# A change to a kernel

A Trainium2 kernel in raw Bass. Each change is traced through the code before it is run; then its result is given, and at the end why.

## The inputs

From the reference program:

~~~python
kernel_name = 'mk_gnn_resnorm_d2_gnn_r32_349ee1'
~~~

The reference program's inputs, by name, type and shape:

~~~text
x: float32 [3125, 16]
src: int32 [103125]
dst: int32 [103125]
edge_attr_16: float32 [103125, 16]
L0_gnn_W_tp: float32 [16, 16, 16]
L0_gnn_weight: float32 [16, 16]
L0_gnn_bias: float32 [16]
L1_gnn_kernel: float32 [16, 256]
L1_gnn_bias: float32 [256]
~~~

## The kernel

This version passes the check below. Parts that the changes do not touch are left out, as marked.

~~~python
import concourse.bass as bass
from concourse import mybir
from contextlib import ExitStack
def bass_gnn_resnorm_two_layers(
    nc: bass.Bass,
    x: bass.AP,
    src: bass.AP,
    dst: bass.AP,
    edge_T: bass.AP,
    tp_T: bass.AP,
    weight_T: bass.AP,
    bias0: bass.AP,
# ... lines 13 to 15 left out
):
    BF16 = mybir.dt.bfloat16
    F32, F16, I32, I16 = mybir.dt.float32, mybir.dt.float16, mybir.dt.int32, mybir.dt.int16
# ... lines 19 to 21 left out
    N, C = x.shape
    E = src.shape[0]
    P = 125
    PF = 128
    T = 25
    BE = P * T
    NB = E // BE
    U = 3
    NJ = NB // U
    CHUNKS = [4, 4, 4, 4, 3, 3, 3]
    START = [sum(CHUNKS[:k]) for k in range(len(CHUNKS))]
    NK = len(CHUNKS)
    CM = max(CHUNKS)
    WIN = 128
    LO = 8
    HI = 392
# ... lines 38 to 44 stand in the diff
    R = 3 * C
    EXP, ONE = 0x7F800000, 1 << 23
    TOP = (127 + 14 + 127) * ONE
    X1S = float(2 ** 12)
    MSGX = 23
    dst16_d = nc.dram_tensor("dst16_scratch", [NB, BE], I16, kind="Internal").ap()
    w0_d = nc.dram_tensor("window_scratch", [2, NB], F32, kind="Internal").ap()
    xtab_d = [nc.dram_tensor(f"node_parts{l}", [NP * S, 2 * C], F16, kind="Internal").ap() for l in range(2)]
    ef_d = nc.dram_tensor("edge_parts", [R, E], BF16, kind="Internal").ap()
    ctx = ExitStack()
    with ctx:
        def sb(name, shape, dt):
            return ctx.enter_context(nc.sbuf_tensor(name, shape, dt))
        def sem(name):
            return ctx.enter_context(nc.semaphore(name))
        w0s = sb("w0s", [NB, 2], F32)
        w0b = sb("w0b", [WIN, 2, NB], F32)
        span = sb("span", [WIN, NB], F32)
        spanmax = sb("spanmax", [1, 1], F32)
        npass = sb("npass", [1, 4], I32)
        pcol = sb("pcol", [128, 1], F32)
# ... lines 66 to 72 stand in the diff
        widx = [sb(f"widx{l}", [WIN, NB], I32) for l in range(2)]
        widx_cur = sb("widx_cur", [WIN, U], I32)
        win = sb("win", [WIN, U, 2 * C], F16)
# ... lines 76 to 97 stand in the diff
        kst = sb("kst", [2 * R + 2, C * C], F16)
        kf = sb("kf", [2 * R + 2, C * C], F32)
        kh = sb("kh", [2 * R + 2, C * C], F16)
        kl = sb("kl", [2 * R + 2, C * C], F16)
        kw = sb("kw", [2 * R + 2, 2], F32)
        efr = sb("efr", [P, U, EW], F32)
# ... lines 104 to 106 left out
        xn = sb("xn", [NP, S, C], F32)
        y = sb("y", [NP, S, C], F32)
        yd = sb("yd", [NP, S, C], F32)
        yq = sb("yq", [NP, S, C], F32)
# ... lines 111 to 113 left out
        wtp = sb("wtp", [C, C, C], F32)
        wtr = (hoh[0:C, :, :, :].rearrange("p a b c -> p (a b c)")[:, 0:2 * C * LO * C].bitcast(F32)
               .rearrange("p (u l v) -> p u l v", u=C, l=LO))
        wtt = sb("wtt", [C, C], F32)
        wrep = sb("wrep", [128, C * C], F32)
        wblk = work[:, LO * C * C:2 * LO * C * C].rearrange("p (l n) -> p l n", l=LO)
        b0 = sb("b0", [NP, C], F32)
# ... lines 121 to 132 left out
        ps = ctx.enter_context(nc.psum_tensor("ps", [128, 8, 512], F32))
        acc = ps[:, 0, 0:HI]
        G_SPLIT = 16
        s_in, s_dst, s_wts = sem("s_in"), sem("s_dst"), sem("s_wts")
        s_w0, s_wb, s_d16 = sem("s_w0"), sem("s_wb"), sem("s_d16")
        s_minmax, s_cast = sem("s_minmax"), sem("s_cast")
        s_pool = sem("s_pool")
        s_gp = sem("s_gp")
# ... lines 141 to 146 left out
        s_wt, s_wrep = sem("s_wt"), sem("s_wrep")
        s_wblk = sem("s_wblk")
# ... lines 149 to 152 left out
        s_sp_waits, s_pool_waits = sem("s_sp_waits"), sem("s_pool_waits")
        class Layer:
            def __init__(self, l):
                def slots(name):
                    return [sem(f"{name}{l}_{i}") for i in range(U)]
# ... lines 158 to 166 left out
                self.hi_ready = sem(f"hi_ready{l}")
                self.e_high, self.e_mid = sem(f"e_high{l}"), sem(f"e_mid{l}")
                self.e_rest, self.e_split = sem(f"e_rest{l}"), sem(f"e_split{l}")
                self.e_max = sem(f"e_max{l}")
                self.mask_ready = sem(f"mask_ready{l}")
                self.gathered = sem(f"gathered{l}")
# ... lines 173 to 186 stand in the diff
                self.acc_ready = sem(f"acc_ready{l}")
        L = [Layer(0), Layer(1)]
        def block_done(b):
            return b + (1 + U)
        def slot_free(b):
            return b + 1
        def chunk_done(q):
            return q + (1 + CR)
        def ring_free(q):
            return q + (1 + CR - NK)
        def banks_free(q):
# ... lines 198 to 211 stand in the diff
                first(r)
                each_block(eng, r, step)
        block = ctx.enter_context(nc.Block())
        @block.sync
        def _(sp):
            sp.dma_start(dst32, dst.rearrange("(b e) -> b e", b=NB)).then_inc(s_dst, 16)
            sp.wait_ge(s_pool, 1)
# ... lines 219 to 239 stand in the diff
            sp.wait_ge(s_d16, 16)
            sp.wait_ge(s_ready, 1)
            def loads(z, b, n, u, i):
                sp.wait_ge(z.woh_ready, slot_free(n))
                sp.sem_inc(s_sp_waits, 1)
                sp.dma_start(dstb[:, i, :], dst16_d[bass.ds(b, 1), :].broadcast_to([WIN, BE])
                             ).then_inc(z.dst_in[i], 16)
                sp.wait_ge(z.hi_ready, slot_free(n))
# ... lines 248 to 254 stand in the diff
                sp.wait_ge(z.e_max, slot_free(n))
                sp.sem_inc(s_sp_waits, 1)
                sp.dma_start(efr[:, i, :], edge_T.rearrange("c e -> (c e)").rearrange("(b p n) -> b p n", b=NB, p=P)
                             [bass.ds(b, 1), :, :].rearrange("o p n -> (o p) n")).then_inc(z.ef_in[i], 16)
            over_passes(sp, lambda r: None, loads0)
            sp.wait_ge(s_ef, 1)
# ... lines 261 to 267 stand in the diff
                for g in range(2):
                    sp.dma_start(est[R * g:R * (g + 1), i, 0:BE], ef_d[:, bass.ds(b * BE, BE)]
                                 ).then_inc(L[1].edge_in[i], 16)
            over_passes(sp, lambda r: None, loads1)
# ... lines 272 to 278 left out
        def _(pool):
            nc.gpsimd.memset(xn[:], 0.0)
# ... lines 281 to 287 stand in the diff
            nc.gpsimd.memset(zeros[:], 0.0).then_inc(s_gp, 1)
            pool.wait_ge(s_gp, 1)
            nc.gpsimd.affine_select(out=ident[:], in_=ident[:], compare_op=ALU.not_equal, fill=1.0, base=0,
                                    pattern=[[-1, 128]], channel_multiplier=1)
            nc.gpsimd.affine_select(out=lo_of_p[:], in_=lo_of_p[:], compare_op=ALU.is_ge, fill=0.0, base=0,
                                    pattern=[[-C, LO]], channel_multiplier=1).then_inc(s_gp, 1)
            nc.gpsimd.affine_select(out=kw[:, 0:1], in_=kw[:, 0:1], compare_op=ALU.is_ge, fill=0.0, base=R - 1,
                                    pattern=[[0, 1]], channel_multiplier=-1).then_inc(s_gp, 1)
            pool.wait_ge(s_gp, 3)
            nc.gpsimd.affine_select(out=lo_of_p[:], in_=lo_of_p[:], compare_op=ALU.is_ge, fill=0.0, base=C - 1,
# ... lines 298 to 307 stand in the diff
                pool.sem_inc(s_pool_waits, 1)
                nc.gpsimd.tensor_copy(widx_cur[:, i:i + 1], widx[z.l][:, bass.ds(b, 1)]).then_inc(z.idx_cur, 1)
                pool.wait_ge(z.idx_cur, n + 1)
                pool.sem_inc(s_pool_waits, 1)
                nc.gpsimd.indirect_dma_start(
                    out=win[:, i, :], out_offset=None, in_=xtab_d[z.l],
                    in_offset=bass.IndirectOffsetOnAxis(ap=widx_cur[:, i:i + 1].bitcast(U32), axis=0),
                ).then_inc(z.win_in[i], 16)
            def move(z, r):
                nc.gpsimd.tensor_scalar(widxf[z.l][:], widxf[z.l][:], float(WIN), float(N - 1), ALU.add, ALU.min
                                        ).then_inc(z.idx_next, 1)
                pool.wait_ge(z.idx_next, r * 2 + 1)
                pool.sem_inc(s_pool_waits, 1)
                nc.gpsimd.tensor_copy(widx[z.l][:], widxf[z.l][:]).then_inc(z.idx_next, 1)
                pool.wait_ge(z.idx_next, r * 2 + 2)
                pool.sem_inc(s_pool_waits, 1)
            def split_edges(z, b, n, u, i):
                pool.wait_ge(z.ef_in[i], u * 16 + 16)
                pool.sem_inc(s_pool_waits, 1)
                nc.gpsimd.tensor_copy(eparts[:, 0, :], efr[:, i, :]).then_inc(z.e_high, 1)
                pool.wait_ge(z.e_high, n + 1)
                pool.sem_inc(s_pool_waits, 1)
                nc.gpsimd.tensor_tensor(er1[:], efr[:, i, :], eparts[:, 0, :], ALU.subtract).then_inc(z.e_rest, 1)
                pool.wait_ge(z.e_rest, n + 1)
                pool.sem_inc(s_pool_waits, 1)
                nc.gpsimd.tensor_copy(eparts[:, 1, :], er1[:]).then_inc(z.e_mid, 1)
                pool.wait_ge(z.e_mid, n + 1)
                pool.sem_inc(s_pool_waits, 1)
                nc.gpsimd.tensor_tensor(eparts[:, 2, :], er1[:], eparts[:, 1, :], ALU.subtract).then_inc(z.e_split, 1)
                pool.wait_ge(z.e_split, block_done(n))
                pool.sem_inc(s_pool_waits, 1)
# ... lines 339 to 400 stand in the diff
            pool.wait_ge(s_em, 1)
            nc.gpsimd.partition_all_reduce(emx[:, 1:2], emx[:, 0:1], 128, ABSMAX).then_inc(s_ema, 1)
            pool.wait_ge(s_xtab, 32)
            layer(L[1])
        @block.scalar
        def _(act):
            act.wait_ge(s_dst, 16)
            nc.scalar.copy(dst16, dst32).then_inc(s_cast, 1)
            act.wait_ge(s_wrep, 1)
            nc.scalar.copy(wrep[:], ps[:, 2, 0:C * C]).then_inc(s_wrep, 1)
            act.wait_ge(s_ready, 1)
            def copy_gathered(z, n, i):
                act.wait_ge(z.gathered, block_done(n))
                if z.l == 0:
                    act.wait_ge(z.v_ready, blocks_chunks_free(n))
                    nc.scalar.copy(gparts[:, i, :, :].rearrange("p t c -> p (t c)"),
                                   ps[0:P, 1:3, :].rearrange("p a n -> p (a n)")[:, 0:T * 2 * C]).then_inc(z.g_copied, 1)
                else:
                    act.wait_ge(z.prod_ready, blocks_chunks_free(n))
                    nc.scalar.activation(gsum[:, i, :, :], ps[0:P, 1, 0:T * C].rearrange("p (t c) -> p t c", t=T),
                                         ACT.Copy, scale=mscf[0:P, 0:1]).then_inc(z.g_copied, 1)
            def distances(z, n, q, k, i, c):
                if k == 0:
                    act.wait_ge(z.hi_ready, block_done(n))
                act.wait_ge(z.hoh_act, banks_free(q))
                for a in range(ACT_TILES[z.l][k]):
                    t = START[k] + a
                    ins = nc.scalar.activation(habs[:, c, a, :], iota_hi[:], ACT.Abs, bias=nhi8[:, i, t:t + 1])
                ins.then_inc(z.abs_ready, 1)
            def one_hots(z, q, k, c):
                m = ACT_TILES[z.l][k]
                act.wait_ge(z.abs_ready, q + 1)
# ... lines 433 to 444 stand in the diff
                act.sem_inc(z.mh_ready, CR)
                if z.l:
# ... lines 447 to 466 stand in the diff
            act.wait_ge(L[0].acc_ready, 1)
            nc.scalar.activation(accs[:], acc, ACT.Copy, scale=invf[:, 0:1]).then_inc(s_accs, 1)
            act.wait_ge(s_var, 1)
            nc.scalar.sqrt(st[:, 2, :], st[:, 1, :]).then_inc(s_std, 1)
            layer(L[1])
            act.wait_ge(L[1].acc_ready, 1)
# ... lines 473 to 476 left out
        def _(dve):
            chain = [0]
            def link(ins):
                chain[0] += 1
                ins.then_inc(s_dv, 1)
                dve.wait_ge(s_dv, chain[0])
# ... lines 483 to 489 stand in the diff
            dve.wait_ge(s_in, 11 * 16)
            nc.vector.tensor_reduce(mx[0:NP, 0:1], xn[:].rearrange("p s c -> p (s c)"), AX.X, ALU.max,
# ... lines 492 to 497 stand in the diff
            link(nc.vector.tensor_scalar(scl[:], mxe[:], -1.0, float(TOP), ALU.mult, ALU.add))
            def split(values, scale):
                link(nc.vector.tensor_scalar(yd[:], values[:], scale, None, ALU.mult))
                link(nc.vector.tensor_copy(xpart[:, :, 0, :], yd[:]))
                nc.vector.tensor_tensor(xpart[:, :, 1, :], yd[:], xpart[:, :, 0, :], ALU.subtract
                                        ).then_inc(s_xpart, 1)
            split(xn, scf[0:NP, 0:1])
            dve.wait_ge(s_wb, 16)
            dve.wait_ge(s_pool, 2)
            for l in range(2):
                nc.vector.tensor_scalar(wnode[l][:], w0b[:, 0, :], pcol[:, 0:1], None, ALU.add)
                link(nc.vector.tensor_scalar(widxf[l][:], w0b[:, 0, :], pcol[:, 0:1], float(N - 1), ALU.add, ALU.min))
                nc.vector.tensor_copy(widx[l][:], widxf[l][:])
            link(nc.vector.tensor_tensor(span[:], w0b[:, 1, :], w0b[:, 0, :], ALU.subtract))
# ... lines 512 to 514 left out
            nc.vector.tensor_scalar(npass[:, 0:1], npass[:, 2:3], 1.0, None, ALU.add).then_inc(s_ready, 1)
            dve.wait_ge(s_ready, 1)
            link(nc.vector.tensor_scalar(kf[:], kf[:], scf[0:2 * R + 2, 1:2], None, ALU.mult))
            link(nc.vector.tensor_copy(kh[:], kf[:]))
            link(nc.vector.tensor_tensor(kl[:], kf[:], kh[:], ALU.subtract))
# ... lines 520 to 525 stand in the diff
                nc.vector.tensor_scalar(woh[:, i, 0:BE], dstb[:, i, :], wnode[z.l][:, bass.ds(b, 1)], None, ALU.is_equal
                                        ).then_inc(z.woh_ready, 1)
# ... lines 528 to 541 stand in the diff
                nc.vector.tensor_reduce(em[:, bass.ds(b, 1)], efr[:, i, :], AX.X, ALU.max, apply_absolute_value=True
# ... lines 543 to 560 stand in the diff
                    dve.wait_ge(z.g_copied, block_done(n))
                dve.wait_ge(z.b_ready, chunk_done(q))
                dve.wait_ge(z.half_ready, ring_free(q))
                t, m = START[k], CHUNKS[k]
                nc.vector.tensor_tensor(
                    prod[:, k, 0:m, :, :],
# ... lines 567 to 579 stand in the diff
                dve.sem_inc(z.mask_ready, U)
# ... lines 581 to 594 stand in the diff
                        if k == 0:
                            dve.wait_ge(z.mask_ready, block_done(n))
# ... lines 597 to 623 stand in the diff
                    each_block(dve, r, step)
                    nc.vector.tensor_scalar(wnode[z.l][:], wnode[z.l][:], float(WIN), None, ALU.add).then_inc(z.moved, 1)
                    dve.wait_ge(z.moved, r + 1)
            def layer_norm(res, which):
                link(nc.vector.tensor_reduce(st[:, 0, :], y[:], AX.X, ALU.add))
                link(nc.vector.tensor_scalar(st[:, 0, :], st[:, 0, :], 1.0 / C, None, ALU.mult))
                link(nc.vector.tensor_tensor(yd[:], y[:], st[:, 0, :].unsqueeze(2).broadcast_to([NP, S, C]), ALU.subtract))
                link(nc.vector.tensor_tensor(yq[:], yd[:], yd[:], ALU.mult))
                link(nc.vector.tensor_reduce(st[:, 1, :], yq[:], AX.X, ALU.add))
                nc.vector.tensor_scalar(st[:, 1, :], st[:, 1, :], 1.0 / C, 1e-5, ALU.mult, ALU.add).then_inc(s_var, 1)
# ... lines 634 to 637 left out
            dve.wait_ge(L[0].e_max, U + 1)
            link(nc.vector.tensor_reduce(emx[0:P, 0:1], em[:], AX.X, ALU.max))
            nc.vector.tensor_scalar(emx[:, 0:1], emx[:, 0:1], 1.0, None, ALU.max).then_inc(s_em, 1)
            for a in range(A):
                dve.wait_ge(s_q, a + 1)
                for h in range(4):
                    ins = nc.vector.tensor_tensor(
# ... lines 645 to 647 left out
                ins.then_inc(s_qd, 1)
# ... lines 649 to 659 left out
            dve.sem_inc(s_msc, 1)
# ... lines 661 to 670 left out
        def _(pe):
            pe.wait_ge(s_wt, 1)
            for u in range(C):
                ins = nc.tensor.matmul(ps[:, 2, u * C:(u + 1) * C], wtr[:, u, :, :].rearrange("w l v -> w (l v)"),
                                       wtt[:], start=True, stop=True)
            ins.then_inc(s_wrep, 1)
            pe.wait_ge(s_ready, 1)
            def gather(z, n, u, i):
                pe.wait_ge(z.woh_ready, block_done(n))
                pe.wait_ge(z.win_in[i], u * 16 + 16)
                pe.wait_ge(z.g_copied, n + U)
                for t in range(T):
                    edges = woh[:, i, t * P:t * P + PF]
                    if z.l == 0:
                        bank, at = (1, t) if t < G_SPLIT else (2, t - G_SPLIT)
                        ins = nc.tensor.matmul(ps[:, bank, at * 2 * C:(at + 1) * 2 * C], edges, win[:, i, :],
                                               start=True, stop=True)
                    else:
                        for g in range(2):
                            ins = nc.tensor.matmul(ps[:, 1, t * C:(t + 1) * C], edges, win[:, i, g * C:(g + 1) * C],
                                                   start=(g == 0), stop=(g == 1))
                ins.then_inc(z.gathered, 1)
            def edge_matrices(z, n, u, q, k, i, c):
                if k == 0:
                    pe.wait_ge(z.edge_in[i], u * 32 + 32)
                pe.wait_ge(z.prod_ready, banks_free(q))
                for a in range(CHUNKS[k]):
                    t = START[k] + a
# ... lines 699 to 707 stand in the diff
                                               skip_group_check=True)
                ins.then_inc(z.scattered, 1)
            def layer(z):
                pe.sem_inc(z.gathered, U)
                pe.sem_inc(z.scattered, CR)
                pe.sem_inc(z.b_ready, CR)
                nc.tensor.matmul(acc, zeros[:, 0:128], zeros[:, 0:HI], start=True, stop=False, skip_group_check=True)
# ... lines 715 to 734 stand in the diff
            layer(L[0])
            pe.wait_ge(s_accs, 1)
            pe.wait_ge(s_wblk, 1)
            for a in range(A):
                if a:
                    pe.wait_ge(s_qd, a)
                for h in range(4):
                    ins = nc.tensor.matmul(ps[0:NP, 2 + h, :], accs[:, a:HI:A],
                                           wblk.rearrange("p l n -> p (l n)")[:, h * 512:(h + 1) * 512],
                                           start=True, stop=True)
                ins.then_inc(s_q, 1)
# ... lines 746 to 748 left out
            for a in range(A):
                nc.tensor.transpose(ps[0:NP, 2 + a, 0:128], accs[:, a:HI:A], ident[:]).then_inc(s_q, 1)
# ... lines 751 to 777 left out
~~~

## The check

Each version is built for the chip and then run in the instruction-level simulator with its race detector on. The run must end, and the outputs must be finite and agree with the reference within bounds. A version can fail by a data race, a semaphore race, a deadlock, NaN or inf, wrong values, a read of memory that it has not written, or a refusal by the build. The simulator fills memory that was never written with NaN and refuses most reads of bytes that still belong to an earlier tile.

## Change 1, to the kernel above

~~~diff
--- before.py
+++ after.py
@@ -38,7 +38,10 @@
     S = 32
     NP = HI * LO // S
     A = S // LO
-    ACT_TILES = [[2, 1, 2, 1, 2, 1, 1], [3, 2, 3, 3, 2, 2, 2]]
+    ACT_TILES = [[2, 1, 2, 1, 1, 1, 1], [3, 2, 3, 3, 2, 2, 2]]
+    POOL_SUMS = [0, 3]
+    DVE_SUMS = [k for k in range(NK) if k not in POOL_SUMS]
+    POOL_CHUNK = NK - 1
     CR = U * NK
     assert NB * BE == E and NB % U == 0 and (U * NK) % 3 == 0 and NP * S == HI * LO >= N
     EW = BE * C // P
@@ -66,7 +69,7 @@
         ident = sb("ident", [128, 128], F32)
         lo_of_p = sb("lo_of_p", [128, LO], F32)
         iota_hi = sb("iota_hi", [P, HI], F16)
-        iota_lo = sb("iota_lo", [P, 2 * LO], I32)
+        iota_lo = sb("iota_lo", [P, 2 * LO, 2], I16)
         zeros = sb("zeros", [P, 512], F16)
         wnode = [sb(f"wnode{l}", [WIN, NB], F32) for l in range(2)]
         widxf = [sb(f"widxf{l}", [WIN, NB], F32) for l in range(2)]
@@ -76,22 +79,23 @@
         dstb = sb("dstb", [WIN, U, BE], I16)
         woh = sb("woh", [WIN, U, BE + PF - P], F16)
         srcr = sb("srcr", [P, U, T], I32)
-        lor = sb("lor", [P, U, T], I32)
+        lor = sb("lor", [P, U, T, 2], I16)
         hi8 = sb("hi8", [P, U, T], F32)
         nhi8 = sb("nhi8", [P, U, T], F32)
-        lomask = sb("lomask", [P, U, T, 2 * LO], F16)
+        lomask = sb("lomask", [P, U, T, 2 * LO, 2], F16)
         gparts = sb("gparts", [P, U, T, 2 * C], F16)
         gsum = gparts[:].bitcast(F32)
         hoh = sb("hoh", [P, NK, CM, HI], F16)
         habs = sb("habs", [P, 3, max(map(max, ACT_TILES)), HI], F32)
         vst = sb("vst", [P, NK, CM, 2, LO * C], F16)
-        PROD, HALF = NK * CM * C * C, CM * C * C // 2
+        PROD, HALF = NK * CM * C * C, 3 * CM * C * C // 2
         work = sb("work", [128, PROD + HALF + NK * CM * C * C // 4], F32)
         prod = work[0:P, 0:PROD].rearrange("p (s t i j) -> p s t i j", s=NK, t=CM, i=C)
-        half = work[0:P, PROD:PROD + HALF].rearrange("p (t i j) -> p t i j", t=CM, i=C)
+        half = work[0:P, PROD:PROD + HALF].rearrange("p (s t i j) -> p s t i j", s=3, t=CM, i=C)
         quart = work[0:P, PROD + HALF:].rearrange("p (s t i j) -> p s t i j", s=NK, t=CM, i=C)
+        eighth = sb("eighth", [P, CM, C, 2], F32)
         msg = sb("msg", [P, NK, CM, C], F32)
-        mpart = sb("mpart", [P, NK, 2, CM, C], F16)
+        mpart = sb("mpart", [P, NK, CM, 2, C], F16)
         est = sb("est", [2 * R + 2, U, BE + PF - P], BF16)
         dstw = est[0:NB, :, :].rearrange("p u n -> p (u n)")
         dst32, dst16 = dstw[:, 0:2 * BE].bitcast(I32), dstw[:, 2 * BE:3 * BE].bitcast(I16)
@@ -173,14 +177,16 @@
                 self.g_copied = sem(f"g_copied{l}")
                 self.abs_ready = sem(f"abs_ready{l}")
                 self.hoh_act = sem(f"hoh_act{l}")
+                self.hoh_pool = sem(f"hoh_pool{l}")
                 self.v_ready = sem(f"v_ready{l}")
                 self.scattered = sem(f"scattered{l}")
                 self.b_ready = sem(f"b_ready{l}")
                 self.prod_ready = sem(f"prod_ready{l}")
                 self.half_ready = sem(f"half_ready{l}")
                 self.quart_ready = sem(f"quart_ready{l}")
-                self.m_scaled = sem(f"m_scaled{l}")
-                self.msg_ready = sem(f"msg_ready{l}")
+                self.eighth_ready = sem(f"eighth_ready{l}")
+                self.msg_pool = sem(f"msg_pool{l}")
+                self.msg_dve = sem(f"msg_dve{l}")
                 self.mh_ready = sem(f"mh_ready{l}")
                 self.ml_ready = sem(f"ml_ready{l}")
                 self.moved = sem(f"moved{l}")
@@ -198,14 +204,18 @@
             return q + (1 + CR - 3)
         def blocks_chunks_free(b):
             return b * NK + NK
+        def among_done(n, k, some):
+            return n * len(some) + (some.index(k) + 1 + len(some))
+        def among_free(n, k, some):
+            return n * len(some) + (some.index(k) + 1)
         def passes(eng):
             return eng.value_load(npass[0:1, 0:1], min_val=1, max_val=(N + WIN - 1) // WIN)
         def each_block(eng, r, step):
             with eng.Fori(0, NJ - 1) as j:
                 for i in range(U):
-                    step(j * U + i, r * NB + j * U + i, r * NJ + j, i, False)
+                    step(j * U + i, r * NB + j * U + i, r * NJ + j, i, U)
             for i in range(U):
-                step((NJ - 1) * U + i, r * NB + (NJ - 1) * U + i, r * NJ + (NJ - 1), i, i == U - 1)
+                step((NJ - 1) * U + i, r * NB + (NJ - 1) * U + i, r * NJ + (NJ - 1), i, U - 1 - i)
         def over_passes(eng, first, step):
             n = passes(eng)
             with eng.Fori(0, n) as r:
@@ -219,21 +229,21 @@
             sp.dma_start(xn[0:96, :, :], x[0:96 * S, :].rearrange("(p s) c -> p s c", s=S)).then_inc(s_in, 16)
             sp.dma_start(xn[96:97, :, :], x[96 * S:97 * S, :].rearrange("(p s) c -> p s c", s=S)).then_inc(s_in, 16)
             sp.dma_start(xn[97:98, 0:N - 97 * S, :], x[97 * S:N, :].rearrange("(p s) c -> p s c", p=1)).then_inc(s_in, 16)
+            sp.dma_start(wtp[:], tp_T).then_inc(s_wts, 16)
+            sp.dma_start(wtt[:], weight_T).then_inc(s_wts, 16)
+            sp.dma_start(b0[:], bias0.rearrange("(p n) -> p n", p=1).broadcast_to([NP, C])).then_inc(s_wts, 16)
             for g in range(6):
                 sp.dma_start(kf[g * C:(g + 1) * C, :], kern).then_inc(s_in, 16)
             for g in range(2):
                 sp.dma_start(kf[2 * R + g:2 * R + g + 1, :], bias1.rearrange("(p n) -> p n", p=1)).then_inc(s_in, 16)
+            sp.wait_ge(s_cast, 1)
+            sp.dma_start(dst16_d, dst16).then_inc(s_d16, 16)
             sp.wait_ge(s_minmax, 1)
             sp.dma_start(w0_d.rearrange("k b -> b k"), w0s[:], allow_slow_non_contiguous=True).then_inc(s_w0, 16)
             sp.wait_ge(s_w0, 16)
             sp.dma_start(w0b[:].rearrange("p k b -> p (k b)"),
                          w0_d.rearrange("k b -> (k b)").rearrange("(o n) -> o n", o=1).broadcast_to([WIN, 2 * NB])
                          ).then_inc(s_wb, 16)
-            sp.wait_ge(s_cast, 1)
-            sp.dma_start(dst16_d, dst16).then_inc(s_d16, 16)
-            sp.dma_start(wtp[:], tp_T).then_inc(s_wts, 16)
-            sp.dma_start(wtt[:], weight_T).then_inc(s_wts, 16)
-            sp.dma_start(b0[:], bias0.rearrange("(p n) -> p n", p=1).broadcast_to([NP, C])).then_inc(s_wts, 16)
             sp.wait_ge(s_xpart, 1)
             sp.dma_start(xtab_d[0].rearrange("(p s) c -> p (s c)", s=S),
                          xpart[:].rearrange("p s k c -> p (s k c)")).then_inc(s_xtab, 16)
@@ -248,7 +258,7 @@
                 sp.sem_inc(s_sp_waits, 1)
                 sp.dma_start(srcr[:, i, :], src.rearrange("(b p t) -> b p t", b=NB, p=P)[bass.ds(b, 1), :, :]
                              .rearrange("o p t -> (o p) t")).then_inc(z.src_in[i], 16)
-            def loads0(b, n, u, i, last):
+            def loads0(b, n, u, i, left):
                 z = L[0]
                 loads(z, b, n, u, i)
                 sp.wait_ge(z.e_split, slot_free(n))
@@ -261,7 +271,7 @@
             sp.wait_ge(s_xpart, 2)
             sp.dma_start(xtab_d[1].rearrange("(p s) c -> p (s c)", s=S),
                          xpart[:].rearrange("p s k c -> p (s k c)")).then_inc(s_xtab, 16)
-            def loads1(b, n, u, i, last):
+            def loads1(b, n, u, i, left):
                 loads(L[1], b, n, u, i)
                 sp.wait_ge(L[1].b_ready, blocks_chunks_free(n))
                 sp.sem_inc(s_sp_waits, 1)
@@ -281,7 +291,7 @@
             nc.gpsimd.memset(kf[:], 0.0).then_inc(s_pool, 1)
             nc.gpsimd.iota(pcol[:], [[0, 1]], base=0, channel_multiplier=1, allow_small_or_imprecise_dtypes=True)
             nc.gpsimd.iota(iota_hi[:], [[LO, HI]], base=0, channel_multiplier=0, allow_small_or_imprecise_dtypes=True)
-            nc.gpsimd.iota(iota_lo[:], [[1, LO], [0, 2]], base=0, channel_multiplier=0)
+            nc.gpsimd.iota(iota_lo[:].rearrange("p (g l) w -> p g l w", g=2), [[0, 2], [1, LO], [0, 2]], base=0, channel_multiplier=0)
             nc.gpsimd.memset(ident[:], 0.0)
             nc.gpsimd.memset(lo_of_p[:], 1.0)
             nc.gpsimd.memset(kw[:], 1.0)
@@ -298,10 +308,12 @@
                                     pattern=[[C, LO]], channel_multiplier=-1)
             nc.gpsimd.affine_select(out=kw[:, 0:1], in_=kw[:, 0:1], compare_op=ALU.not_equal, fill=1.0, base=-2 * R,
                                     pattern=[[0, 1]], channel_multiplier=1).then_inc(s_pool, 1)
+            pool.wait_ge(s_pool, 2)
+            nc.gpsimd.memset(est[2 * R:2 * R + 2, :, :].rearrange("p u n -> p (u n)").bitcast(I32), 0x3F803F80
+                             ).then_inc(s_gp, 1)
+            pool.wait_ge(s_gp, 4)
             pool.wait_ge(s_mx, 1)
             nc.gpsimd.partition_all_reduce(mxa[:], mx[:], 128, ABSMAX).then_inc(s_mxa, 1)
-            pool.wait_ge(s_wts, 48)
-            nc.gpsimd.tensor_copy(wtr, wtp[:].unsqueeze(2).broadcast_to([C, C, LO, C])).then_inc(s_wt, 1)
             pool.wait_ge(s_ready, 1)
             def window(z, b, n, u, i):
                 pool.wait_ge(z.gathered, slot_free(n))
@@ -339,62 +351,102 @@
                 nc.gpsimd.dma_start(
                     ef_d.rearrange("(k c) e -> k (c e)", k=3).rearrange("k (b p n) -> b p k n", b=NB, p=P)
                     [bass.ds(b, 1), :, :, :].rearrange("o p k n -> (o p) k n"), eparts[:]).then_inc(z.ef_out[i], 16)
+            def one_hot(z, n, i):
+                k = POOL_CHUNK
+                a, t = CHUNKS[k] - 1, START[k] + CHUNKS[k] - 1
+                pool.wait_ge(z.hi_ready, block_done(n))
+                pool.wait_ge(z.scattered, ring_free(n * NK + k))
+                pool.sem_inc(s_pool_waits, 1)
+                nc.gpsimd.tensor_scalar(hoh[:, k, a, :], iota_hi[:], hi8[:, i, t:t + 1], None, ALU.is_equal
+                                        ).then_inc(z.hoh_pool, 1)
             def halves(q, k, c):
-                z = L[1]
-                n = CHUNKS[k]
+                z, m = L[1], CHUNKS[k]
                 pool.wait_ge(z.prod_ready, chunk_done(q))
-                pool.wait_ge(z.quart_ready, q + CR)
-                pool.sem_inc(s_pool_waits, 1)
-                nc.gpsimd.tensor_tensor(half[:, 0:n, :, :], prod[:, k, 0:n, :, 0:C // 2],
-                                        prod[:, k, 0:n, :, C // 2:C], ALU.add).then_inc(z.half_ready, 1)
+                pool.wait_ge(z.quart_ready, banks_free(q))
+                pool.sem_inc(s_pool_waits, 1)
+                nc.gpsimd.tensor_tensor(half[:, c, 0:m, :, :], prod[:, k, 0:m, :, 0:C // 2],
+                                        prod[:, k, 0:m, :, C // 2:C], ALU.add).then_inc(z.half_ready, 1)
+            def quarters(n, q, k, c):
+                z, m = L[1], CHUNKS[k]
                 pool.wait_ge(z.half_ready, chunk_done(q))
-                pool.wait_ge(z.msg_ready, ring_free(q))
-                pool.sem_inc(s_pool_waits, 1)
-                nc.gpsimd.tensor_tensor(quart[:, k, 0:n, :, :], half[:, 0:n, :, 0:C // 4],
-                                        half[:, 0:n, :, C // 4:C // 2], ALU.add).then_inc(z.quart_ready, 1)
+                if k in POOL_SUMS:
+                    pool.wait_ge(z.eighth_ready, among_free(n, k, POOL_SUMS))
+                else:
+                    pool.wait_ge(z.msg_dve, among_free(n, k, DVE_SUMS))
+                pool.sem_inc(s_pool_waits, 1)
+                nc.gpsimd.tensor_tensor(quart[:, k, 0:m, :, :], half[:, c, 0:m, :, 0:C // 4],
+                                        half[:, c, 0:m, :, C // 4:C // 2], ALU.add).then_inc(z.quart_ready, 1)
+            def eighths(n, q, k):
+                z, m = L[1], CHUNKS[k]
+                pool.wait_ge(z.quart_ready, chunk_done(q))
+                pool.wait_ge(z.msg_pool, among_done(n, k, POOL_SUMS) - 1)
+                pool.sem_inc(s_pool_waits, 1)
+                nc.gpsimd.tensor_tensor(eighth[:, 0:m, :, :], quart[:, k, 0:m, :, 0:2], quart[:, k, 0:m, :, 2:4],
+                                        ALU.add).then_inc(z.eighth_ready, 1)
+            def messages(n, q, k):
+                z, m = L[1], CHUNKS[k]
+                pool.wait_ge(z.eighth_ready, among_done(n, k, POOL_SUMS))
+                pool.wait_ge(z.ml_ready, ring_free(q))
+                pool.sem_inc(s_pool_waits, 1)
+                nc.gpsimd.tensor_tensor(msg[:, k, 0:m, :], eighth[:, 0:m, :, 0], eighth[:, 0:m, :, 1],
+                                        ALU.add).then_inc(z.msg_pool, 1)
             def lows(q, k, c):
                 z = L[1]
                 n = CHUNKS[k]
                 pool.wait_ge(z.mh_ready, chunk_done(q))
                 pool.wait_ge(z.v_ready, ring_free(q))
                 pool.sem_inc(s_pool_waits, 1)
-                nc.gpsimd.tensor_tensor(mpart[:, k, 1, 0:n, :], msg[:, k, 0:n, :], mpart[:, k, 0, 0:n, :],
+                nc.gpsimd.tensor_tensor(mpart[:, k, 0:n, 1, :], msg[:, k, 0:n, :], mpart[:, k, 0:n, 0, :],
                                         ALU.subtract).then_inc(z.ml_ready, 1)
             def layer(z):
-                def step(b, n, u, i, last):
+                def step(b, n, u, i, left):
                     if not z.l:
                         split_edges(z, b, n, u, i)
-                    if not last:
-                        u1, i1 = (u + 1 if i == U - 1 else u), (i + 1) % U
-                        window(z, b + 1, n + 1, u1, i1)
+                        one_hot(z, n, i)
+                    if left >= 2:
+                        window(z, b + 2, n + 2, (u + 1 if i else u), (i + 2) % U)
                     if z.l:
                         for k in range(NK):
                             q, c = n * NK + k, (i * NK + k) % 3
-                            if k + 2 < NK or not last:
-                                halves(q + 2, (k + 2) % NK, (c + 2) % 3)
-                            if k + 1 < NK or not last:
+                            n2, k2 = n + (k + 2) // NK, (k + 2) % NK
+                            if k + 2 < NK or left:
+                                quarters(n2, q + 2, k2, (c + 2) % 3)
+                            if k + 3 < NK or left:
+                                halves(q + 3, (k + 3) % NK, c)
+                            if k2 in POOL_SUMS and (k + 2 < NK or left):
+                                eighths(n2, q + 2, k2)
+                            if k + 1 < NK or left:
                                 lows(q + 1, (k + 1) % NK, (c + 1) % 3)
+                            if k2 in POOL_SUMS and (k + 2 < NK or left):
+                                messages(n2, q + 2, k2)
                     else:
                         pool.wait_ge(z.ef_out[i], u * 16 + 16)
                         pool.sem_inc(s_pool_waits, 1)
                 pool.sem_inc(z.e_split, U)
+                pool.sem_inc(z.hoh_pool, U)
                 pool.sem_inc(z.half_ready, CR)
                 pool.sem_inc(z.quart_ready, CR)
                 pool.sem_inc(z.ml_ready, CR)
+                pool.sem_inc(z.eighth_ready, len(POOL_SUMS))
+                pool.sem_inc(z.msg_pool, len(POOL_SUMS))
                 n = passes(pool)
                 with pool.Fori(0, n) as r:
                     window(z, 0, r * NB, r * NJ, 0)
+                    window(z, 1, r * NB + 1, r * NJ, 1)
                     if z.l:
                         q = r * NB * NK
                         halves(q, 0, 0)
                         halves(q + 1, 1, 1)
+                        for k in range(2):
+                            quarters(r * NB, q + k, k, k)
+                            if k in POOL_SUMS:
+                                eighths(r * NB, q + k, k)
+                                messages(r * NB, q + k, k)
+                        halves(q + 2, 2, 2)
                         lows(q, 0, 0)
                     each_block(pool, r, step)
                     move(z, r)
-            pool.wait_ge(s_wrep, 2)
-            for lo in range(LO):
-                ins = nc.gpsimd.tensor_scalar(wblk[:, lo, :], wrep[:], lo_of_p[:, lo:lo + 1], None, ALU.mult)
-            ins.then_inc(s_wblk, 1)
+            pool.wait_ge(s_wrep, 1)
             pool.wait_ge(s_xtab, 16)
             layer(L[0])
             pool.sem_inc(s_ef, 1)
@@ -433,12 +485,14 @@
                 act.wait_ge(z.scattered, ring_free(q))
                 nc.scalar.activation(hoh[:, k, 0:m, :], habs[:, c, 0:m, :], ACT.Relu, bias=1.0, scale=-1.0
                                      ).then_inc(z.hoh_act, 1)
-            def highs(q, k, c):
-                z = L[1]
-                n = CHUNKS[k]
-                act.wait_ge(z.msg_ready, chunk_done(q))
+            def highs(n, q, k):
+                z, m = L[1], CHUNKS[k]
+                if k in POOL_SUMS:
+                    act.wait_ge(z.msg_pool, among_done(n, k, POOL_SUMS))
+                else:
+                    act.wait_ge(z.msg_dve, among_done(n, k, DVE_SUMS))
                 act.wait_ge(z.v_ready, ring_free(q))
-                nc.scalar.copy(mpart[:, k, 0, 0:n, :], msg[:, k, 0:n, :]).then_inc(z.mh_ready, 1)
+                nc.scalar.copy(mpart[:, k, 0:m, 0, :], msg[:, k, 0:m, :]).then_inc(z.mh_ready, 1)
             def layer(z):
                 act.sem_inc(z.g_copied, U)
                 act.sem_inc(z.hoh_act, CR)
@@ -447,20 +501,23 @@
                     act.wait_ge(s_msc, 1)
                 def first(r):
                     copy_gathered(z, r * NB, 0)
-                    distances(z, r * NB, r * NB * NK, 0, 0, 0)
+                    for k in range(2):
+                        distances(z, r * NB, r * NB * NK + k, k, 0, k)
+                    one_hots(z, r * NB * NK, 0, 0)
                     if z.l:
-                        highs(r * NB * NK, 0, 0)
-                def step(b, n, u, i, last):
+                        highs(r * NB, r * NB * NK, 0)
+                def step(b, n, u, i, left):
                     for k in range(NK):
                         q, c = n * NK + k, (i * NK + k) % 3
-                        if k + 1 < NK:
-                            distances(z, n, q + 1, k + 1, i, (c + 1) % 3)
-                        elif not last:
-                            distances(z, n + 1, q + 1, 0, (i + 1) % U, (c + 1) % 3)
-                        one_hots(z, q, k, c)
-                        if z.l and (k + 1 < NK or not last):
-                            highs(q + 1, (k + 1) % NK, (c + 1) % 3)
-                        if k == 4 and not last:
+                        if k + 2 < NK:
+                            distances(z, n, q + 2, k + 2, i, (c + 2) % 3)
+                        elif left:
+                            distances(z, n + 1, q + 2, k + 2 - NK, (i + 1) % U, (c + 2) % 3)
+                        if k + 1 < NK or left:
+                            one_hots(z, q + 1, (k + 1) % NK, (c + 1) % 3)
+                        if z.l and (k + 1 < NK or left):
+                            highs(n + (k + 1) // NK, q + 1, (k + 1) % NK)
+                        if k == 2 and left:
                             copy_gathered(z, n + 1, (i + 1) % U)
                 over_passes(act, first, step)
             layer(L[0])
@@ -483,7 +540,6 @@
             dve.wait_ge(s_dst, 16)
             nc.vector.tensor_reduce(w0s[:, 0:1], dst32, AX.X, ALU.min)
             nc.vector.tensor_reduce(w0s[:, 1:2], dst32, AX.X, ALU.max).then_inc(s_minmax, 1)
-            nc.vector.memset(est[2 * R:2 * R + 2, :, :], 1.0)
             nc.vector.memset(woh[:, :, BE:], 0.0)
             nc.vector.memset(emx[:], 1.0)
             link(nc.vector.memset(mx[:], 1e-20))
@@ -492,6 +548,8 @@
                                     apply_absolute_value=True)
             link(nc.vector.tensor_reduce(mx[0:2 * R + 2, 1:2], kf[:], AX.X, ALU.max, apply_absolute_value=True))
             nc.vector.tensor_scalar(mx[:], mx[:], 1e-20, None, ALU.max).then_inc(s_mx, 1)
+            dve.wait_ge(s_wts, 48)
+            nc.vector.tensor_copy(wtr, wtp[:].unsqueeze(2).broadcast_to([C, C, LO, C])).then_inc(s_wt, 1)
             dve.wait_ge(s_mxa, 1)
             link(nc.vector.tensor_single_scalar(mxe[:], mxa[:].bitcast(I32), EXP, ALU.bitwise_and))
             nc.vector.tensor_scalar(inv[:], mxe[:], -float(14 * ONE), None, ALU.add)
@@ -520,6 +578,10 @@
             link(nc.vector.tensor_scalar(kw[:, 1:2], kw[:, 0:1], -1.0, 1.0, ALU.mult, ALU.add))
             link(nc.vector.tensor_scalar(kl[:], kl[:], kw[:, 1:2], None, ALU.mult))
             link(nc.vector.scalar_tensor_tensor(kst[:], kh[:], kw[:, 0:1], kl[:], ALU.mult, ALU.add))
+            dve.wait_ge(s_wrep, 2)
+            for lo in range(LO):
+                ins = nc.vector.tensor_scalar(wblk[:, lo, :], wrep[:], lo_of_p[:, lo:lo + 1], None, ALU.mult)
+            ins.then_inc(s_wblk, 1)
             def window_one_hot(z, b, n, u, i):
                 dve.wait_ge(z.dst_in[i], u * 16 + 16)
                 dve.wait_ge(z.gathered, slot_free(n))
@@ -528,14 +590,19 @@
             def split_src(z, n, u, i):
                 dve.wait_ge(z.src_in[i], u * 16 + 16)
                 dve.wait_ge(z.hoh_act, blocks_chunks_free(n))
-                nc.vector.tensor_single_scalar(lor[:, i, :], srcr[:, i, :], LO - 1, ALU.bitwise_and
+                if not z.l:
+                    dve.wait_ge(z.hoh_pool, slot_free(n))
+                nodes = srcr[:, i, :].bitcast(I16)[:, 0:2 * T:2]
+                nc.vector.tensor_single_scalar(lor[:, i, :, :], nodes.unsqueeze(2).broadcast_to([P, T, 2]), LO - 1,
+                                               ALU.bitwise_and
                                                ).then_inc(z.lo_ready, 1)
                 dve.wait_ge(z.lo_ready, n + 1)
-                nc.vector.tensor_tensor(hi8[:, i, :], srcr[:, i, :], lor[:, i, :], ALU.subtract)
-                nc.vector.tensor_tensor(nhi8[:, i, :], lor[:, i, :], srcr[:, i, :], ALU.subtract
+                nc.vector.tensor_tensor(hi8[:, i, :], nodes, lor[:, i, :, 0], ALU.subtract)
+                nc.vector.tensor_tensor(nhi8[:, i, :], lor[:, i, :, 0], nodes, ALU.subtract
                                         ).then_inc(z.hi_ready, 1)
-                nc.vector.tensor_tensor(lomask[:, i, :, :], lor[:, i, :].unsqueeze(2).broadcast_to([P, T, 2 * LO]),
-                                        iota_lo[:].unsqueeze(1).broadcast_to([P, T, 2 * LO]), ALU.is_equal
+                nc.vector.tensor_tensor(lomask[:, i, :, :, :],
+                                        lor[:, i, :, :].unsqueeze(2).broadcast_to([P, T, 2 * LO, 2]),
+                                        iota_lo[:].unsqueeze(1).broadcast_to([P, T, 2 * LO, 2]), ALU.is_equal
                                         ).then_inc(z.mask_ready, 1)
             def largest_edge(z, b, n, u, i):
                 dve.wait_ge(z.ef_in[i], u * 16 + 16)
@@ -543,18 +610,17 @@
                                         ).then_inc(z.e_max, 1)
             def one_hots(z, q, k, i, c):
                 dve.wait_ge(z.scattered, ring_free(q))
-                for a in range(ACT_TILES[z.l][k], CHUNKS[k]):
+                for a in range(ACT_TILES[z.l][k], CHUNKS[k] - (not z.l and k == POOL_CHUNK)):
                     t = START[k] + a
                     nc.vector.tensor_scalar(hoh[:, k, a, :], iota_hi[:], hi8[:, i, t:t + 1], None, ALU.is_equal)
             def spread(z, k, i, c, parts):
                 t, n = START[k], CHUNKS[k]
-                mask = (lomask[:, i, t:t + n, :].rearrange("p t (l w) -> p t l w", w=2).unsqueeze(3)
-                        .broadcast_to([P, n, LO, C // 2, 2]))
-                for g in range(2):
-                    part = parts[g].rearrange("p t (c w) -> p t c w", w=2).unsqueeze(2).broadcast_to([P, n, LO, C // 2, 2])
-                    ins = nc.vector.tensor_tensor(
-                        vst[:, k, 0:n, g, :].rearrange("p t (l c w) -> p t l c w", l=LO, w=2), part, mask, ALU.mult)
-                ins.then_inc(z.v_ready, 1)
+                mask = (lomask[:, i, t:t + n, :, :].rearrange("p t (g l) w -> p (t g) l w", g=2).unsqueeze(3)
+                        .broadcast_to([P, 2 * n, LO, C // 2, 2]))
+                nc.vector.tensor_tensor(
+                    vst[:, k, 0:n, :, :].rearrange("p t g (l c w) -> p (t g) l c w", l=LO, w=2),
+                    parts.rearrange("p t (g c w) -> p (t g) c w", g=2, w=2).unsqueeze(2)
+                    .broadcast_to([P, 2 * n, LO, C // 2, 2]), mask, ALU.mult).then_inc(z.v_ready, 1)
             def products(n, q, k, i, c):
                 z = L[1]
                 if k == 0:
@@ -567,13 +633,12 @@
                     ps[0:P, 2 + 2 * c:4 + 2 * c, :].rearrange("p a n -> p (a n)")[:, 0:m * C * C]
                     .rearrange("p (t i j) -> p t i j", t=m, i=C),
                     gsum[:, i, t:t + m, :].unsqueeze(2).broadcast_to([P, m, C, C]), ALU.mult).then_inc(z.prod_ready, 1)
-            def messages(q, k, c):
-                z = L[1]
-                m = CHUNKS[k]
+            def messages(n, q, k):
+                z, m = L[1], CHUNKS[k]
                 dve.wait_ge(z.quart_ready, chunk_done(q))
                 dve.wait_ge(z.ml_ready, ring_free(q))
                 nc.vector.tensor_reduce(msg[:, k, 0:m, :], quart[:, k, 0:m, :, :], AX.X, ALU.add
-                                        ).then_inc(z.msg_ready, 1)
+                                        ).then_inc(z.msg_dve, 1)
             def layer(z):
                 dve.sem_inc(z.woh_ready, U)
                 dve.sem_inc(z.hi_ready, U)
@@ -581,14 +646,14 @@
                 dve.sem_inc(z.e_max, U)
                 dve.sem_inc(z.v_ready, CR)
                 dve.sem_inc(z.prod_ready, CR)
-                dve.sem_inc(z.msg_ready, CR)
-                def step(b, n, u, i, last):
+                dve.sem_inc(z.msg_dve, len(DVE_SUMS))
+                def step(b, n, u, i, left):
                     u1, i1 = (u + 1 if i == U - 1 else u), (i + 1) % U
                     for k in range(NK):
                         q, c = n * NK + k, (i * NK + k) % 3
-                        if k == 1 and not last:
+                        if k == 0 and left:
                             window_one_hot(z, b + 1, n + 1, u1, i1)
-                        if k == 3 and not last:
+                        if k == 3 and left:
                             split_src(z, n + 1, u1, i1)
                         if k == 5 and not z.l:
                             largest_edge(z, b, n, u, i)
@@ -597,27 +662,28 @@
                             if z.l == 0:
                                 dve.wait_ge(z.g_copied, block_done(n))
                         if z.l:
-                            if k + 2 < NK:
-                                products(n, q + 2, k + 2, i, (c + 2) % 3)
-                            elif not last:
-                                products(n + 1, q + 2, k + 2 - NK, i1, (c + 2) % 3)
+                            if k + 3 < NK:
+                                products(n, q + 3, k + 3, i, c)
+                            elif left:
+                                products(n + 1, q + 3, k + 3 - NK, i1, c)
                             one_hots(z, q, k, i, c)
-                            if k + 1 < NK or not last:
-                                messages(q + 1, (k + 1) % NK, (c + 1) % 3)
+                            if (k + 1) % NK in DVE_SUMS and (k + 1 < NK or left):
+                                messages(n + (k + 1) // NK, q + 1, (k + 1) % NK)
                             dve.wait_ge(z.ml_ready, chunk_done(q))
-                            spread(z, k, i, c, [mpart[:, k, g, 0:CHUNKS[k], :] for g in range(2)])
+                            spread(z, k, i, c, mpart[:, k, 0:CHUNKS[k], :, :].rearrange("p t g c -> p t (g c)"))
                         else:
                             one_hots(z, q, k, i, c)
                             t = START[k]
-                            spread(z, k, i, c, [gparts[:, i, t:t + CHUNKS[k], g * C:(g + 1) * C] for g in range(2)])
+                            spread(z, k, i, c, gparts[:, i, t:t + CHUNKS[k], :])
                 def first(r):
                     n = r * NB
                     window_one_hot(z, 0, n, r * NJ, 0)
                     split_src(z, n, r * NJ, 0)
                     if z.l:
-                        products(n, n * NK, 0, 0, 0)
-                        products(n, n * NK + 1, 1, 0, 1)
-                        messages(n * NK, 0, 0)
+                        for k in range(3):
+                            products(n, n * NK + k, k, 0, k)
+                        if 0 in DVE_SUMS:
+                            messages(n, n * NK, 0)
                 cnt = passes(dve)
                 with dve.Fori(0, cnt) as r:
                     first(r)
@@ -699,9 +765,11 @@
                     ins = nc.tensor.matmul(ps[:, 2 + 2 * c + a // 2, (a % 2) * C * C:(a % 2 + 1) * C * C],
                                            est[:, i, t * P:t * P + PF], kst[:], start=True, stop=True)
                 ins.then_inc(z.b_ready, 1)
-            def scatter(z, q, k, c):
+            def scatter(z, n, q, k):
                 pe.wait_ge(z.v_ready, chunk_done(q))
                 pe.wait_ge(z.hoh_act, chunk_done(q))
+                if not z.l and k == POOL_CHUNK:
+                    pe.wait_ge(z.hoh_pool, block_done(n))
                 for a in range(CHUNKS[k]):
                     for g in range(2):
                         ins = nc.tensor.matmul(acc, vst[:, k, a, g, :], hoh[:, k, a, :], start=False, stop=False,
@@ -715,20 +783,20 @@
                 def first(r):
                     gather(z, r * NB, r * NJ, 0)
                     if z.l:
-                        for k in range(3):
-                            edge_matrices(z, r * NB, r * NJ, r * NB * NK + k, k, 0, k)
-                def step(b, n, u, i, last):
+                        for k in range(4):
+                            edge_matrices(z, r * NB, r * NJ, r * NB * NK + k, k, 0, k % 3)
+                def step(b, n, u, i, left):
                     u1 = u + 1 if i == U - 1 else u
                     for k in range(NK):
                         q, c = n * NK + k, (i * NK + k) % 3
-                        if k == 3 and not last:
+                        if z.l:
+                            if k + 4 < NK:
+                                edge_matrices(z, n, u, q + 4, k + 4, i, (c + 1) % 3)
+                            elif left:
+                                edge_matrices(z, n + 1, u1, q + 4, k + 4 - NK, (i + 1) % U, (c + 1) % 3)
+                        if k == 1 and left:
                             gather(z, n + 1, u1, (i + 1) % U)
-                        if z.l:
-                            if k + 3 < NK:
-                                edge_matrices(z, n, u, q + 3, k + 3, i, c)
-                            elif not last:
-                                edge_matrices(z, n + 1, u1, q + 3, k + 3 - NK, (i + 1) % U, c)
-                        scatter(z, q, k, c)
+                        scatter(z, n, q, k)
                 over_passes(pe, first, step)
                 nc.tensor.matmul(acc, zeros[:, 0:128], zeros[:, 0:HI], start=False, stop=True, skip_group_check=True
                                  ).then_inc(z.acc_ready, 1)
~~~

### Trace

1. Hunks in order.
- Constants: `ACT_TILES[0][4]` 2→1; `POOL_SUMS=[0,3]`, so `DVE_SUMS=[1,2,4,5,6]`, `POOL_CHUNK=6`.
- Buffers: `iota_lo` and `lor` become I16 pairs; `lomask` doubles; `half` gets 3 slots; `eighth` is new; `mpart` is reordered.
- Semaphores: `hoh_pool`, `eighth_ready`, `msg_pool`, `msg_dve` added; `m_scaled`, `msg_ready` removed. `among_done/free` are new; `last` becomes `left`.
- SP: the weight loads and the dst16 store move earlier.
- Pool: I16 iota, `est` ones memset, `one_hot`, split sums, windows two ahead; `wtr` and `wblk` leave it.
- ACT: distances two ahead, one-hots one ahead, gather copy at k==2.
- DVE: `wtr`, `wblk`, I16 `split_src`, merged `spread`, products three ahead.
- PE: edge matrices four ahead, gather at k==1, wait on `hoh_pool`.

2. Space. With C=16: `lomask` 2400→4800 bytes, `half` 2048→6144, `eighth` 512; growth is 7008 bytes per partition. The large buffers are `hoh` 21952, `habs` 14112, `vst` 14336, `work` 41984, `est` 18768, `dstb` 18750, `woh` 18768. Adding the other printed ones gives about 185 KB, against about 213 KB usable according to the Trainium skill's SBUF page. Some declarations are left out, but the margin over the printed ones is near 28 KB. Four semaphores are added net over both layers.

3. Setup on Pool. Is the ones value intact? 0x3F803F80 has set bits from 29 down to 7, 23 bits, so it is exact even through fp32, and each half is bf16 1.0. `est` has 3*3128=9384 bf16 per row, an even count. Rows 96 and 97 are written; edge loads write rows 0 to 95. `s_gp` counts 1, 2, 3, then 4. The bytes reach PE by `s_gp` 4 → `s_mxa` → DVE → `s_ready` → PE. Closed.

4. The iota. `nc.gpsimd.iota(iota_lo[:].rearrange(...), [[0, 2], [1, LO], [0, 2]]...)` writes an I16 tensor of shape [P,2,8,2] holding l. The two other printed iotas write F32 and F16 and pass `allow_small_or_imprecise_dtypes=True`; this one, formerly I32, does not. Could the builder count I16 as small? The values 0 to 7 fit, but the printed lines do not settle the flag's rule. This stays a residual build risk.

5. `wtr` aliases `hoh`, 4096 f16 from offset 0, hence chunks 0 to 2. DVE writes it after `s_wts` 48, PE reads it after `s_wt`, and ACT waits `s_wrep` 1 before it writes `hoh`. DVE waits `s_wrep` 2. Pool writes only chunk 6, from element 9408.
Bank 2: ACT copies `wrep` from it, and layer 0's gather writes it for t>=16. Pool now waits only `s_wrep` 1 where it waited 2, so can a gather overtake the copy? The gather needs `woh_ready` at `block_done(n)`, and DVE's `window_one_hot` comes after `dve.wait_ge(s_wrep, 2)`. Closed.
`lo_of_p` is complete behind `s_pool` 2, which DVE waited earlier. Pool's last select on `kw` carries the increment behind the `lo_of_p` select, on a queue the Trainium skill's PSUM page calls strict FIFO. That page's sister GPSIMD page warns of a Pool reader on another core; here the reader is DVE behind the completion semaphore, each instruction completing on all eight cores.

6. `split_src`. The even I16 words of an int32 below 3136 are its low halves. `lor` is [P,25,2]; `hi8` = nodes − `lor[...,0]`. `lomask` is indexed (g l) w, with l from iota.
Spread: `lomask` strides t=32, g=16; `vst` t=256, g=128; parts t=32, g=16. Each has g count 2, so (t g) merges, and each operand remains partition plus four dims, as before. `mpart` [CM,2,C] merges likewise.

7. `hi8` gains a Pool reader. For block n, DVE waits `hoh_pool >= n+1` with 3 preloaded, so blocks through n−3 are read. Pool waits `hi_ready` n+4, block n's increment, which sits on the `nhi8` write behind the `hi8` write on DVE's in-order queue. Closed.

8. Chunk 6, layer 0: ACT a=0, DVE range(1,2), Pool a=2, covering 3. Pool waits `scattered` at `ring_free(7n+6)`, meaning chunk 7n−1 is done. PE waits `hoh_pool` n+4, meaning block n. Can Pool and PE wait in a circle? Chunk 7n−1 needs Pool's block n−1 only. Gather(n+1) needs window(n+1), issued in Pool step n−1. No cycle.

9. Windows. Prologue 0 and 1; step i=0 issues slot 2 at u, i=1 slot 0 at u+1, i=2 slot 1 at u+1. Loop `left`=3; tail `left`=2,1,0, so the last window is NB−1, in tail i=0. `gathered >= n+3` for window n+2 means gather n−1 is done, which freed that slot. Closed.

10. Layer 1 banks. Edge(q+4) uses slot (c+1)%3 and waits `prod_ready` q+4+19, with 21 preloaded: q+2 products done, so q+1 has been read out. Products(q+3) need b(q+3), issued in PE step q−1. First trips: PE k=0..3, where k=3 waits product 0; DVE makes products 0..2 after the gather copy. No cycle. Gather(n+1) needs the copy of block n, issued by ACT in step n−1 at k==2.

11. Sums. Halves(q+3) overwrite `half` slot c after q+1 quarters, so slot q was read. Pool chunk 0: `quart` waits `eighth_ready` 2n+1 with 2 preloaded, meaning 2n−1 eighths, chunk 0 of block n−1 included. DVE chunk 4 (index 2): `msg_dve` 5n+3 with 5 preloaded, meaning 5n−2, block n−1's index 2 included. `eighth` is single: `msg_pool` 2n+idx+2 means all previous messages are done. `msg` slots wait `ml_ready` ring, and lows follow highs by `mh_ready`.
First trip: halves 0,1; quarters 0; eighth 0; message 0; quarters 1; halves 2; lows 0 after ACT highs 0. Step q=0: quarters 2, halves 3 (product 3 from DVE step 0), lows 1 after DVE message 1, messages skipped since k2=2. Middle, k=5: k2=0, n2=n+1 consistent in Pool and ACT. Last block: `left`=0 stops at k2 and k+3 beyond 6, as DVE and PE do. Counts balance.

12. ACT: distances(q+2) needs `hoh_act` q one-hots, that is through q−1, which frees the `habs` slot. Block n+1 distances come at k=5 and DVE's `split_src` at k=3. Copy(n+1) waits products or spreads through block n−2. Closed.

13. Between layers, DVE's `wblk` in `work` is read by PE before `s_q`, and layer 1's products follow on DVE. Pool's layer 0 `hoh` and `hi8` accesses precede PE's scatter, `acc_ready` and `s_q`. Aliases in the left-out lines cannot be judged.

14. Weighing. No race, cycle or miscount follows from the printed lines. The riskiest new access is layer 0's gather into bank 2 under the weakened Pool wait, closed by `dve.wait_ge(s_wrep, 2)` ahead of `woh_ready`. What remains is the I16 iota without its flag, which would be met at build. The forecast is a pass.

Verdict before the run: it passes the check (chance of passing: 77 in 100).

### Result

The version passed the check.

## Why change 1 passed

A near version failed with a data race:

~~~text
RaceCondition: Serialization hazard (Pool instruction with Q7 core 6 writing SBUF partitions 96-111 then Pool instruction with Q7 core 0 writing SBUF partitions 96-111): the earlier instruction is Pool instruction #16 and engine Pool is only synchronized with Pool instructions through #14 when the current instruction issues; two Q7 cores both reading, or both writing, the same 16 SBUF partitions at the same time can corrupt data and hang the Pool engine (seen on trn2 hardware). Make the Pool engine wait for the earlier instruction's completion before it issues the current one.
Earlier instruction:
[cut]
~~~

From that version to this one:

~~~diff
--- before.py
+++ after.py
@@ -302,5 +302,4 @@
             nc.gpsimd.affine_select(out=lo_of_p[:], in_=lo_of_p[:], compare_op=ALU.is_ge, fill=0.0, base=0,
                                     pattern=[[-C, LO]], channel_multiplier=1).then_inc(s_gp, 1)
-            nc.gpsimd.memset(est[2 * R:2 * R + 2, :, :].rearrange("p u n -> p (u n)").bitcast(I32), 0x3F803F80)
             nc.gpsimd.affine_select(out=kw[:, 0:1], in_=kw[:, 0:1], compare_op=ALU.is_ge, fill=0.0, base=R - 1,
                                     pattern=[[0, 1]], channel_multiplier=-1).then_inc(s_gp, 1)
@@ -310,4 +309,8 @@
             nc.gpsimd.affine_select(out=kw[:, 0:1], in_=kw[:, 0:1], compare_op=ALU.not_equal, fill=1.0, base=-2 * R,
                                     pattern=[[0, 1]], channel_multiplier=1).then_inc(s_pool, 1)
+            pool.wait_ge(s_pool, 2)
+            nc.gpsimd.memset(est[2 * R:2 * R + 2, :, :].rearrange("p u n -> p (u n)").bitcast(I32), 0x3F803F80
+                             ).then_inc(s_gp, 1)
+            pool.wait_ge(s_gp, 4)
             pool.wait_ge(s_mx, 1)
             nc.gpsimd.partition_all_reduce(mxa[:], mx[:], 128, ABSMAX).then_inc(s_mxa, 1)
~~~

The most fragile place is the `est` memset moved onto Pool. `est[2 * R:2 * R + 2, ...]` starts at partition 96. Q7 cores are counted from the operand's start, so core 0 writes those rows, while in a start-0 operand such as `lo_of_p` or `kw` core 6 serves 96-111. Two cores must not write the same 16 partitions at once; that rule comes from the message, and the core counting is settled.

The near version issued the memset right after the first `lo_of_p` select, with only `pool.wait_ge(s_gp, 1)` before it. Its message names #16 with core 6, then core 0, and Pool synchronized only through #14. The pair is not named; likely #16 is that select, and #14 the `zeros` memset whose increment was waited on.

Here `pool.wait_ge(s_pool, 2)` stands before the memset. That count needs the increment on the final `kw` select. Each core takes instructions in order, so core 6 is also past the preceding `lo_of_p` select. After the memset, `pool.wait_ge(s_gp, 4)` keeps the start-0 `partition_all_reduce` from overlapping it. The near version also had a `kw` select following its memset with no wait between; the move removes that pair too. What happens with only one of the two new waits is not run.

On a chip. No chip run of this version is shown, and a pass in the simulator leaves that open.

The trace in hindsight. The forecast was right. Steps 7 to 12 closed the ring counts, and these recount correctly: 21 preloads less 19 give the three-bank distance, and 5n+3 less 5 covers block n−1's chunk 4. Step 3 checked the memset's value, size and visibility to PE, and counted `s_gp` to 4, but never asked which Q7 core writes partition 96, so the two waits that protect the memset went untested. Step 5 cited Pool queue and core order only for `lo_of_p`. The pass settles step 4's doubt: the builder accepts the I16 iota without its flag. Step 2's total and step 13's aliases rested partly on left-out lines; the pass settles both for build and simulator.

To carry over. When a Pool compute instruction on an operand starting above partition 0 is added among start-0 Pool instructions, work out which Q7 core serves each 16 partitions and require a completion wait on both sides wherever the core changes.
